# A change to a kernel

A Trainium2 kernel in raw Bass. Each change is traced through the code before it is run; then its result is given, and at the end why.

## The inputs

From the reference program:

~~~python
kernel_name = 'mk_decoder_preln_d1_seqx_r4_0d1588'
~~~

The reference program's inputs, by name, type and shape:

~~~text
x: float32 [4, 512, 256]
ctx_1024: float32 [4, 512, 256]
fside_Bx1xSxS2_0: float32 [4, 1, 512, 512]
L0_attn_Wq: float32 [256, 256]
L0_attn_Wk: float32 [256, 256]
L0_attn_Wv: float32 [256, 256]
L0_attn_q_gamma: float32 [16]
L0_attn_q_beta: float32 [16]
L0_attn_k_gamma: float32 [16]
L0_attn_k_beta: float32 [16]
L0_attn_Wo: float32 [256, 256]
L0_attn_bo: float32 [256]
L0_xattn_Wq: float32 [1024, 256]
L0_xattn_Wk: float32 [1024, 256]
L0_xattn_Wv: float32 [1024, 256]
L0_xattn_Wo: float32 [256, 1024]
L0_ffn_gate_w: float32 [256, 8]
L0_ffn_gate_up_w: float32 [8, 256, 1024]
L0_ffn_down_w: float32 [8, 512, 256]
~~~

## The kernel

This version passes the check below. Parts that the changes do not touch are left out, as marked.

~~~python
import math
from contextlib import ExitStack
import concourse.bass as bass
from concourse import mybir
F32 = mybir.dt.float32
F32R = mybir.dt.float32r
U32 = mybir.dt.uint32
I32 = mybir.dt.int32
ALU = mybir.AluOpType
ACT = mybir.ActivationFunctionType
AX = mybir.AxisListType
P = 128
EPS = 1e-5
BIG = 3.0e38
MASKED = -1.0e30
TOP = 2
RSQRT_BITS = float(0x5F3759DF)
def build(nc, x, ctx_in, fside, wqkv, head_affine, rope, wo1, bo, wq2, wk2, wv2, wo2, gate_w, gate_up_w, down_w, out):
    B, S, D = x.shape
    H = 16
    HD = D // H
    E2 = wq2.shape[1]
    HD2 = E2 // H
    T = S // P
    KD = D // P
    SLOT = 32
    GH = P // SLOT
# ... lines 28 to 31 left out
    F = F2 // 2
    FT = F // P
    NT = B * T
# ... lines 35 to 40 left out
    TILES = (B * S * TOP + NE * (P - 1)) // P
    TILES += TILES % 2
    SPARE_TILES = TILES - B * S * TOP // P
    REGION = B * S + P
    SPARE = NE * REGION
    ROWS = SPARE + SPARE_TILES * P
    xs_dram = nc.dram_tensor("xs_dram", [ROWS, D], F32, kind="Internal").ap()
    ys_dram = nc.dram_tensor("ys_dram", [TILES * P, D], F32, kind="Internal").ap()
    with ExitStack() as ctx:
        def sb(name, shape, dt=F32):
            return ctx.enter_context(nc.sbuf_tensor(name, shape, dt))
        bank = ctx.enter_context(nc.psum_tensor("bank", [P, 8, 512], F32))
# ... lines 53 to 60 left out
        with ExitStack() as att:
            def sa(name, shape, dt=F32):
                return att.enter_context(nc.sbuf_tensor(name, shape, dt))
# ... lines 64 to 84 left out
            with nc.sbuf_tensor("qkv", [P, T, 3 * D], F32) as qkv:
# ... lines 86 to 121 left out
            scattered = att.enter_context(nc.semaphore("scattered"))
            with nc.semaphore("loaded") as loaded, nc.semaphore("pool_set") as pool_set, \
                    nc.semaphore("tab") as tab, \
                    nc.sbuf_tensor("btmp", [P, T, 2 * GH, HD], F32) as btmp, nc.Block() as block:
                LOADS = 12
# ... lines 127 to 174 left out
                def _(dve):
                    dve.wait_ge(loaded, 16 * LOADS)
                    HH = HD // 2
# ... lines 178 to 212 left out
            def ln_pool(pool, steps, root):
                pool.wait_ge(steps, 2 * T + 1)
                nc.gpsimd.tensor_tensor(rstd[:], rstd[:], half_neg[:, 0:T], ALU.pow).then_inc(root, 1)
            QKV_PARTS = ((0, 2 * D), (2 * D, 3 * D))
            def f32(ap):
                return ap.bitcast(F32)
            with ExitStack() as stage:
                def sem(name):
                    return stage.enter_context(nc.semaphore(name))
                xn0 = stage.enter_context(nc.sbuf_tensor("xn0", [P, T, D], F32))
                xT0 = stage.enter_context(nc.sbuf_tensor("xT0", [P, KD, S], F32))
# ... lines 224 to 227 left out
                def _(sp):
                    sp.dma_start(xa[:], x_v[0]).then_inc(x_in, 16)
                @block.gpsimd
                def _(pool):
                    ln_pool(pool, steps, root)
                @block.vector
                def _(dve):
                    ln_vector(dve, xa, xn0, lambda t: dve.wait_ge(x_in, 16), lambda: None, steps, root, xn_ready)
                @block.tensor
                def _(pe):
                    for k in range(KD):
                        for t in range(T):
                            if k == 0:
                                pe.wait_ge(xn_ready, t + 1)
                            mm = nc.tensor.transpose(bank[:, k, t * P:(t + 1) * P], xn0[:, t, k * P:(k + 1) * P], ident[:])
                        mm.then_inc(produced, 1)
                    pe.wait_ge(evacuated, KD)
                    for n in range(2 * T):
                        t, (lo, hi) = n // 2, QKV_PARTS[n % 2]
                        if n >= 6:
                            pe.wait_ge(evacuated, KD + n - 5)
                        for k in range(KD):
                            mm = nc.tensor.matmul(bank[:, 2 + n % 6, 0:hi - lo], xT0[:, k, t * P:(t + 1) * P], w_qkv[:, k, lo:hi],
                                                  start=(k == 0), stop=(k == KD - 1))
                        mm.then_inc(produced, 1)
                @block.scalar
                def _(act):
                    for k in range(KD):
                        act.wait_ge(produced, k + 1)
                        nc.scalar.copy(xT0[:, k, :], bank[:, k, :]).then_inc(evacuated, 1)
                    for n in range(2 * T):
                        t, (lo, hi) = n // 2, QKV_PARTS[n % 2]
                        act.wait_ge(produced, KD + n + 1)
                        nc.scalar.copy(qkv[:, t, lo:hi], bank[:, 2 + n % 6, 0:hi - lo]).then_inc(evacuated, 1)
            nc.all_engine_barrier(sems_to_clear=range(x_in.num, evacuated.num + 1))
            LEAD, VALUES_LAG = 4, 9
            U = H * T
            S_BANK, T_BANK, O_BANK, J_BANK = 0, 3, 5, 7
            NPS = 5
            def scatter(n):
                t, j = divmod(n, TOP)
                nc.gpsimd.indirect_dma_start(
                    out=xs_dram, out_offset=bass.IndirectOffsetOnAxis(ap=batch_slot[:, j, t:t + 1], axis=0),
                    in_=xn[:, t, :], in_offset=None).then_inc(scattered, 16)
            class Soft:
                def __init__(self, sem, keys, mask, scale):
                    self.keys, self.mask, self.scale = keys, mask, scale
                    self.scored = sem("scored")
                    self.masked = sem("masked")
                    self.exped = sem("exped")
                    self.inverted = sem("inverted")
                    self.normed = sem("normed")
                    self.turned = sem("turned")
                    self.high = sem("high")
                    self.low = sem("low")
                    self.valued = sem("valued")
                def mask_scores(self, dve, u):
                    dve.wait_ge(self.scored, u + 1)
                    if u >= 3:
                        dve.wait_ge(self.exped, u - 2)
                    n = self.keys(u)
                    nc.vector.tensor_tensor_reduce(s_sb[:, u % 3, 0:n], bank[:, S_BANK + u % 3, 0:n], self.mask(u), -self.scale,
                                                   BIG, ALU.add, ALU.min, negmax[:, u:u + 1]).then_inc(self.masked, 1)
                def exp(self, act, u):
                    act.wait_ge(self.masked, u + 1)
                    if u >= NPS:
                        act.wait_ge(self.turned, u - NPS + 1)
                    n = self.keys(u)
                    nc.scalar.activation(p_sb[:, u % NPS, 0:n], s_sb[:, u % 3, 0:n], ACT.Exp, bias=negmax[:, u:u + 1],
                                         scale=-1.0, accum_out=psum_row[:, u:u + 1]).then_inc(self.exped, 1)
                def invert(self, dve, u):
                    dve.wait_ge(self.exped, u + 1)
                    nc.vector.reciprocal(pinv[:, u:u + 1], psum_row[:, u:u + 1]).then_inc(self.inverted, 1)
                def norm(self, pool, u):
                    pool.wait_ge(self.inverted, u + 1)
                    n = self.keys(u)
                    nc.gpsimd.tensor_scalar(p_sb[:, u % NPS, 0:n], p_sb[:, u % NPS, 0:n], pinv[:, u:u + 1], 1.0,
                                            ALU.mult, ALU.mult).then_inc(self.normed, 1)
                def turn(self, pe, u):
                    pe.wait_ge(self.normed, u + 1)
                    if u >= 2:
                        pe.wait_ge(self.low, u - 1)
                    for kt in range(self.keys(u) // P):
                        mm = nc.tensor.transpose(bank[:, T_BANK + u % 2, kt * P:(kt + 1) * P],
                                                 p_sb[:, u % NPS, kt * P:(kt + 1) * P], ident[:])
                    mm.then_inc(self.turned, 1)
                def halves(self, u, dst):
                    h, t = divmod(u, T)
                    n = self.keys(u) // P
                    return (dst[:, h % 2, 0:n, t * P:(t + 1) * P],
                            bank[:, T_BANK + u % 2, 0:n * P].rearrange("p (k q) -> p k q", k=n))
                def move_high(self, act, u):
                    act.wait_ge(self.turned, u + 1)
                    if u >= 2 * T:
                        act.wait_ge(self.valued, (u // T - 1) * T)
                    dst, src = self.halves(u, pH)
                    nc.scalar.copy(dst, src).then_inc(self.high, 1)
                def move_low(self, dve, u):
                    dve.wait_ge(self.high, u + 1)
                    dst, src = self.halves(u, pL)
                    nc.vector.tensor_tensor(dst, src, f32(self.halves(u, pH)[0]), ALU.subtract).then_inc(self.low, 1)
                def values(self, pe, n, stationary, rows, first_key_only):
                    h, kt = divmod(n, T)
                    if kt == 0:
                        pe.wait_ge(self.low, (h + 1) * T)
                    lo = kt * P if first_key_only else 0
                    for part in (pH, pL):
                        mm = nc.tensor.matmul(bank[0:rows, O_BANK + h % 2, lo:S], stationary(h, kt), part[:, h % 2, kt, lo:S],
                                              start=(kt == 0 and part is pH), stop=(kt == T - 1 and part is pL))
                    mm.then_inc(self.valued, 1)
            def self_attention():
                with ExitStack() as stage:
                    def sem(name):
                        return stage.enter_context(nc.semaphore("s_" + name))
                    def ss(name, shape, dt=F32):
                        return stage.enter_context(nc.sbuf_tensor(name, shape, dt))
                    v_pad = ss("v_pad", [P, T, H, SLOT], F32R)
                    tok = ss("tok", [P, T, 3, GH, SLOT], F32R)
                    qkT = ss("qkT", [P, 2, 3, S], F32R)
                    cen = ss("cen", [P, T, 2 * GH, HD])
                    tmp = ss("tmp", [P, T, 2 * GH, HD])
                    rq = ss("rq", [P, T, 2 * GH, HD])
                    hsum = ss("hsum", [P, T * 2 * GH])
                    hvar = ss("hvar", [P, T * 2 * GH])
                    hstd = ss("hstd", [P, T * 2 * GH])
                    first = c_in = sem("c_in")
                    m_in, v_high, v_low, rope_steps, first_low = sem("m_in"), sem("v_high"), sem("v_low"), sem("rope_steps"), sem("first_low")
                    split_high, split_low, qk_turned, qk_moved = sem("split_high"), sem("split_low"), sem("qk_turned"), sem("qk_moved")
                    soft = Soft(sem, lambda u: (u % T + 1) * P,
                                lambda u: causal[:, S - u % T * P:S - u % T * P + (u % T + 1) * P], SCALE1)
                    biased, stored = sem("biased"), sem("stored")
                    last = stored
                    block = stage.enter_context(nc.Block())
                    UG = GH * T
                    HH = HD // 2
                    NEWTON = [step + str(n) for n in range(3) for step in ("square", "times", "better")]
                    PARTS = ["sum", "center", "squares", "squares_sum", "variance", "shift", "guess", "half", *NEWTON,
                             "scale", "sin0", "sin1", "cos", "add", "beta"]
                    ROPE_UP_TO = {0: "sum", 1: "center", 2: "squares", 4: "guess", 5: "times0", 6: "better1", 7: "better2",
                                  8: "sin1", 9: "add", 10: "beta"}
                    SPLIT_AT, TURN_AT = 11, 13
                    BIAS_AT = 4
                    SCATTER_AT = {g * UG + 4 * n + 2: g * 2 + n for g in range(G1) for n in range(2)}
                    def turn_bank(g, a):
                        return J_BANK if g else O_BANK + a
                    def lower(engine, a):
                        side = slice(HD, 2 * HD) if a < 2 else slice(0, HD)
                        high = slice(0, HD) if a < 2 else slice(HD, 2 * HD)
                        return engine.tensor_tensor(tok[:, :, a, :, side], rq[:, :, min(a, 1) * GH:(min(a, 1) + 1) * GH, :],
                                                    f32(tok[:, :, a, :, high]), ALU.subtract)
                    def group(g):
                        return qkv[:, :, 2 * GH * HD * g:2 * GH * HD * (g + 1)]
                    @block.sync
                    def _(sp):
                        one = bass.ds(b, 1)
                        sp.dma_start(mb[:], m_v[one].rearrange("a p t d -> p (a t) d")).then_inc(m_in, 16)
                        sp.wait_ge(biased, T)
                        sp.dma_start(cb[:], c_v[one].rearrange("a p t d -> p (a t) d")).then_inc(c_in, 16)
                        sp.wait_ge(c_in, 16)
                        sp.wait_ge(m_in, 16)
                    @block.vector
                    def _(dve):
                        def rope(g, part):
                            k = PARTS.index(part)
                            if g or k:
                                dve.wait_ge(rope_steps, len(PARTS) * g + k)
                            x4 = group(g).rearrange("p t (h d) -> p t h d", d=HD)
                            flat = lambda a: a[:].rearrange("p t h d -> p (t h) d")
                            wide = lambda a: a[:, :, None].to_broadcast([P, T * 2 * GH, HD])
                            if part == "sum":
                                ins = nc.vector.tensor_reduce(hsum[:].rearrange("p (t h) -> p t h", t=T), x4, AX.X, ALU.add)
                            elif part == "center":
                                ins = nc.vector.scalar_tensor_tensor(cen[:].rearrange("p t h d -> p t h d"), wide(hsum).rearrange(
                                    "p (t h) d -> p t h d", t=T), -1.0 / HD, x4, ALU.mult, ALU.add)
                            elif part == "squares":
                                ins = nc.vector.tensor_tensor(tmp[:], cen[:], cen[:], ALU.mult)
                            elif part == "squares_sum":
# ... lines 405 to 407 left out
                            elif part == "shift":
                                ins = nc.vector.tensor_scalar(hstd[:].bitcast(I32), hvar[:].bitcast(I32), 1, None, ALU.logical_shift_right)
                            elif part == "guess":
                                ins = nc.vector.tensor_scalar(hstd[:].bitcast(I32), hstd[:].bitcast(I32), -1.0, RSQRT_BITS, ALU.mult, ALU.add)
                            elif part == "half":
                                ins = nc.vector.tensor_scalar(hvar[:], hvar[:], -0.5, None, ALU.mult)
                            elif part.startswith("square"):
                                ins = nc.vector.tensor_tensor(hsum[:], hstd[:], hstd[:], ALU.mult)
                            elif part.startswith("times"):
                                ins = nc.vector.tensor_tensor(hsum[:], hsum[:], hvar[:], ALU.mult)
                            elif part.startswith("better"):
                                ins = nc.vector.scalar_tensor_tensor(hstd[:], hsum[:], 1.5, hstd[:], ALU.add, ALU.mult)
                            elif part == "scale":
                                ins = nc.vector.tensor_tensor(flat(cen), flat(cen), wide(hstd), ALU.mult)
                            elif part in ("sin0", "sin1"):
                                half = int(part[-1])
                                cols = slice(half * HH, (half + 1) * HH)
                                ins = nc.vector.tensor_tensor(flat(tmp)[:, :, cols], flat(cen)[:, :, 1 - half:HD:2],
                                                              flat(gsin)[:, :, cols], ALU.mult)
                            elif part == "cos":
                                ins = nc.vector.tensor_tensor(cen[:], cen[:], gcos[:], ALU.mult)
                            elif part == "add":
                                ins = nc.vector.tensor_tensor(cen[:], cen[:], tmp[:], ALU.add)
                            else:
                                if g >= 2:
                                    dve.wait_ge(split_low, 3 * (g - 1))
                                ins = nc.vector.tensor_tensor(rq[:], cen[:], bsum[:], ALU.add)
                            ins.then_inc(rope_steps, 1)
                        for part in PARTS:
                            rope(0, part)
                        done = 0
                        for a in range(3):
                            dve.wait_ge(split_high, a // 2 + 1)
                            lower(nc.vector, a).then_inc(first_low, 1)
                        for i in range(U + LEAD + 1):
                            if i < U:
                                soft.mask_scores(dve, i)
                            if 1 <= i <= U:
                                soft.invert(dve, i - 1)
                            if LEAD + 1 <= i:
                                soft.move_low(dve, i - LEAD - 1)
                            g, k = divmod(i, UG)
                            if g < G1 - 1:
                                end = PARTS.index(ROPE_UP_TO[k]) + 1 if k in ROPE_UP_TO else done
                                for part in PARTS[done:end]:
                                    rope(g + 1, part)
                                done = end % len(PARTS)
                    @block.gpsimd
                    def _(pool):
                        v = qkv[:, :, 2 * D:3 * D].rearrange("p t (h d) -> p t h d", d=HD)
                        pool.wait_ge(v_high, 1)
                        for t in range(T):
                            nc.gpsimd.tensor_tensor(v_pad[:, t, :, HD:2 * HD], v[:, t], f32(v_pad[:, t, :, 0:HD]),
                                                    ALU.subtract).then_inc(v_low, 1)
                        for i in range(U + 1):
                            if i >= 1:
                                soft.norm(pool, i - 1)
                            if BIAS_AT <= i < BIAS_AT + T:
                                t = i - BIAS_AT
                                nc.gpsimd.tensor_tensor(xb[:, t, :], xa[:, t, :], b_o[:], ALU.add).then_inc(biased, 1)
                            g, k = divmod(i, UG)
                            if g < G1 - 1:
                                a = k - SPLIT_AT
                                if 0 <= a < 3:
                                    pool.wait_ge(split_high, 2 * (g + 1) + a // 2 + 1)
                                    lower(nc.gpsimd, a).then_inc(split_low, 1)
                            if i in SCATTER_AT:
                                scatter(SCATTER_AT[i])
                    @block.scalar
                    def _(act):
                        def split_upper(g):
                            act.wait_ge(rope_steps, len(PARTS) * (g + 1))
                            if g:
                                act.wait_ge(qk_turned, 3 * g)
                            nc.scalar.copy(tok[:, :, 0:2, :, 0:HD].rearrange("p t a h d -> p t (a h) d"), rq[:]).then_inc(split_high, 1)
                            nc.scalar.copy(tok[:, :, 2, :, HD:2 * HD], rq[:, :, GH:2 * GH, :]).then_inc(split_high, 1)
                        def move_qk(g, a):
                            act.wait_ge(qk_turned, 3 * g + a + 1)
                            if g >= 2:
                                act.wait_ge(soft.scored, UG * (g - 1))
                            nc.scalar.copy(qkT[:, g % 2, a, :], bank[:, turn_bank(g, a), :]).then_inc(qk_moved, 1)
                        def store(h):
                            g, i = divmod(h, GH)
                            act.wait_ge(soft.valued, T * (h + 1))
                            nc.scalar.copy(o1T[SLOT * i:SLOT * (i + 1), g, :], bank[0:SLOT, O_BANK + h % 2, :]).then_inc(stored, 1)
                        nc.scalar.copy(v_pad[:, :, :, 0:HD], qkv[:, :, 2 * D:3 * D].rearrange("p t (h d) -> p t h d", d=HD)
                                       ).then_inc(v_high, 1)
                        split_upper(0)
                        for a in range(3):
                            move_qk(0, a)
                        for i in range(U + VALUES_LAG + 1):
                            if i < U:
                                soft.exp(act, i)
                            if LEAD <= i < U + LEAD:
                                soft.move_high(act, i - LEAD)
                            g, k = divmod(i, UG)
                            if g < G1 - 1:
                                if k == SPLIT_AT:
                                    split_upper(g + 1)
                                if TURN_AT <= k < TURN_AT + 3:
                                    move_qk(g + 1, k - TURN_AT)
                            n = i - VALUES_LAG
                            if n >= 1 and n % T == 0:
                                store(n // T - 1)
                    @block.tensor
                    def _(pe):
                        def turn_qk(g, a):
                            if g == 0:
                                pe.wait_ge(first_low, a + 1)
                            else:
                                pe.wait_ge(split_low, 3 * (g - 1) + a + 1)
                                pe.wait_ge(qk_moved, 3 * g + a)
                            for t in range(T):
                                mm = nc.tensor.transpose(bank[:, turn_bank(g, a), t * P:(t + 1) * P],
                                                         f32(tok[:, t, a, :, :].rearrange("p h d -> p (h d)")), ident[:])
                            mm.then_inc(qk_turned, 1)
                        def scores(u):
                            h, t = divmod(u, T)
                            g, i = divmod(h, GH)
                            if u % UG == 0:
                                pe.wait_ge(qk_moved, 3 * (g + 1))
                            if u >= 3:
                                pe.wait_ge(soft.masked, u - 2)
                            part = slice(SLOT * i, SLOT * (i + 1))
                            n = max(soft.keys(u), 2 * P)
                            for k in (1, 2):
                                mm = nc.tensor.matmul(bank[:, S_BANK + u % 3, 0:n], qkT[part, g % 2, 0, t * P:(t + 1) * P],
                                                      qkT[part, g % 2, k, 0:n], start=(k == 1), stop=(k == 2))
                            mm.then_inc(soft.scored, 1)
                        for a in range(3):
                            turn_qk(0, a)
                        for i in range(U + VALUES_LAG):
                            if i < U:
                                scores(i)
                            if LEAD <= i < U + LEAD:
                                soft.turn(pe, i - LEAD)
                            n = i - VALUES_LAG
                            if n >= 0:
                                h = n // T
                                if n == 0:
                                    pe.wait_ge(v_low, T)
                                if n % T == 0 and h >= 2:
                                    pe.wait_ge(stored, h - 1)
                                soft.values(pe, n, lambda h, kt: v_pad[:, kt, h, :], SLOT, True)
                            g, k = divmod(i, UG)
                            if g < G1 - 1 and TURN_AT <= k < TURN_AT + 3:
                                turn_qk(g + 1, k - TURN_AT)
                nc.all_engine_barrier(sems_to_clear=range(first.num, last.num + 1))
            def project_pair(w, src, j, ks=range(KD)):
                for k in ks:
                    mm = nc.tensor.matmul(bank[:, J_BANK, :], w[:, k, j * P:(j + 1) * P], src[:, k, :],
                                          start=(k == 0), stop=(k == KD - 1))
                return mm
            LOWER, UPPER = slice(0, P // 2), slice(P // 2, P)
            def k_high(j, done):
                for i, part in enumerate((LOWER, UPPER)):
                    nc.scalar.copy(kH[part, j % 2, i, :], bank[part, J_BANK, :]).then_inc(done, 1)
            def k_low(j, done):
                for i, part in enumerate((LOWER, UPPER)):
                    nc.vector.tensor_tensor(kL[part, j % 2, :], bank[part, J_BANK, :], f32(kH[part, j % 2, i, :]),
                                            ALU.subtract).then_inc(done, 1)
            def k_twice(sp, j, done):
                for i, (src, dst) in enumerate(((LOWER, UPPER), (UPPER, LOWER))):
                    sp.dma_start(f32(kH[dst, j % 2, i, :]), f32(kH[src, j % 2, i, :])).then_inc(done, 16)
            def middle(v2s):
                with ExitStack() as stage:
                    def sem(name):
                        return stage.enter_context(nc.semaphore("m_" + name))
# ... lines 576 to 581 left out
                    VJ = 2 * T
                    @block.sync
                    def _(sp):
                        sp.wait_ge(k_is_high, 2)
                        k_twice(sp, 0, k_is_twice)
                        sp.wait_ge(k_is_twice, 32)
                    @block.gpsimd
                    def _(pool):
                        ln_pool(pool, steps, root)
# ... lines 591 to 620 left out
                    def v_half(n, side):
                        t, half = divmod(n, 2)
                        heads = H // 2
                        return v2s[:, t, half * heads:(half + 1) * heads, side * HD2:(side + 1) * HD2]
# ... lines 625 to 639 left out
                        def v_lower(n):
                            dve.wait_ge(v_high, n + 1)
                            nc.vector.tensor_tensor(v_half(n, 1), bank[:, 6 + n % 2, :].rearrange("p (h d) -> p h d", d=HD2),
                                                    f32(v_half(n, 0)), ALU.subtract).then_inc(v_low, 1)
# ... lines 644 to 656 left out
            def cross_attention(v2s):
                with ExitStack() as stage:
                    def sem(name):
                        return stage.enter_context(nc.semaphore("c_" + name))
                    def ss(name, shape, dt=F32):
                        return stage.enter_context(nc.sbuf_tensor(name, shape, dt))
# ... lines 663 to 667 left out
                    k_is_twice = [sem("k_twice0"), sem("k_twice1")]
                    soft = Soft(sem, lambda u: S, lambda u: mb[:, u % T, :], 1.0)
                    low_out, stored = sem("low_out"), sem("stored")
                    last = stored
                    block = stage.enter_context(nc.Block())
                    UG = GH2 * T
                    K_AT, Q_AT = 0, UG // 2
                    K_END, Q_END = K_AT + KD - 1, Q_AT + KD - 1
                    @block.sync
                    def _(sp):
                        sp.dma_start(xa[:], x_v[bass.ds(b_next, 1)].rearrange("a p t d -> p (a t) d")).then_inc(x_in, 16)
                        for j in range(1, G2):
                            sp.wait_ge(k_is_high, 2 * j)
                            k_twice(sp, j, k_is_twice[j % 2])
                        sp.wait_ge(x_in, 16)
                    @block.tensor
                    def _(pe):
                        def scores(u):
                            h, t = divmod(u, T)
                            j, i = divmod(h, GH2)
                            if u % UG == 0:
                                pe.wait_ge(q_low, 2 * (j + 1))
                                if j:
                                    pe.wait_ge(k_is_low, 2 * j)
                                    pe.wait_ge(k_is_twice[j % 2], 32 * ((j + 1) // 2))
                            if u >= 3:
                                pe.wait_ge(soft.masked, u - 2)
                            mine = (LOWER, UPPER)[i]
                            dst = bank[:, S_BANK + u % 3, :]
                            q = qS[:, j % 2, i, t * P:(t + 1) * P]
                            nc.tensor.matmul(dst, q, kH[:, j % 2, i, :], start=True, stop=False)
                            nc.tensor.matmul(dst, q[mine], kL[mine, j % 2, :], start=False, stop=True).then_inc(soft.scored, 1)
                        project_pair(w_q2, xT, 0).then_inc(q_made, 1)
                        for i in range(U + VALUES_LAG):
                            if i < U:
                                scores(i)
                            if LEAD <= i < U + LEAD:
                                soft.turn(pe, i - LEAD)
                            j, k = divmod(i, UG)
                            if j < G2 - 1 and K_AT <= k <= K_END:
                                if k == K_AT and j:
                                    pe.wait_ge(q_low, 2 * (j + 1))
                                mm = project_pair(w_k2, cT, j + 1, [k - K_AT])
                                if k == K_END:
                                    mm.then_inc(k_made, 1)
                            if j < G2 - 1 and Q_AT <= k <= Q_END:
                                if k == Q_AT:
                                    pe.wait_ge(k_is_low, 2 * (j + 1))
                                mm = project_pair(w_q2, xT, j + 1, [k - Q_AT])
                                if k == Q_END:
                                    mm.then_inc(q_made, 1)
                            n = i - VALUES_LAG
                            if n >= 0:
                                h = n // T
                                if n % T == 0 and h >= 2:
                                    pe.wait_ge(stored, h - 1)
                                soft.values(pe, n, lambda h, kt: v2s[:, kt, h, :], P, False)
                    @block.scalar
                    def _(act):
                        def q_upper(j):
                            act.wait_ge(q_made, j + 1)
                            if j >= 2:
                                act.wait_ge(soft.scored, UG * (j - 1))
                            for i, part in enumerate((LOWER, UPPER)):
                                nc.scalar.copy(qS[part, j % 2, i, :], bank[part, J_BANK, :]).then_inc(q_high, 1)
                        def k_upper(j):
                            act.wait_ge(k_made, j)
                            if j >= 2:
                                act.wait_ge(soft.scored, UG * (j - 1))
                            k_high(j, k_is_high)
                        def lower_out(h):
                            act.wait_ge(soft.valued, T * (h + 1))
                            if h:
                                act.wait_ge(stored, h)
                            nc.scalar.copy(out_low[:], bank[UPPER, O_BANK + h % 2, :]).then_inc(low_out, 1)
                        q_upper(0)
                        for i in range(U + VALUES_LAG + 1):
                            if i < U:
                                soft.exp(act, i)
                            if LEAD <= i < U + LEAD:
                                soft.move_high(act, i - LEAD)
                            j, k = divmod(i, UG)
                            if j < G2 - 1 and k == K_END:
                                k_upper(j + 1)
                            if j < G2 - 1 and k == Q_END:
                                q_upper(j + 1)
                            n = i - VALUES_LAG
                            if n >= 1 and n % T == 0:
                                lower_out(n // T - 1)
                    @block.vector
                    def _(dve):
                        def q_lower(j):
                            for i, (src, dst) in enumerate(((LOWER, UPPER), (UPPER, LOWER))):
                                dve.wait_ge(q_high, 2 * j + i + 1)
                                nc.vector.tensor_tensor(qS[dst, j % 2, i, :], bank[src, J_BANK, :], f32(qS[src, j % 2, i, :]),
                                                        ALU.subtract).then_inc(q_low, 1)
                        def k_lower(j):
                            dve.wait_ge(k_is_high, 2 * j)
                            k_low(j, k_is_low)
                        def store(h):
                            dve.wait_ge(low_out, h + 1)
                            nc.vector.tensor_tensor(o2T[(LOWER, UPPER)[h % 2], h // 2, :], bank[LOWER, O_BANK + h % 2, :],
                                                    out_low[:], ALU.add).then_inc(stored, 1)
                        q_lower(0)
                        for i in range(U + VALUES_LAG + 2):
                            if i < U:
                                soft.mask_scores(dve, i)
                            if 1 <= i <= U:
                                soft.invert(dve, i - 1)
                            if LEAD + 1 <= i < U + LEAD + 1:
                                soft.move_low(dve, i - LEAD - 1)
                            j, k = divmod(i, UG)
                            if j < G2 - 1 and k == K_END + 1:
                                k_lower(j + 1)
                            if j < G2 - 1 and k == Q_END + 1:
                                q_lower(j + 1)
                            n = i - VALUES_LAG - 1
                            if n >= 1 and n % T == 0:
                                store(n // T - 1)
                    @block.gpsimd
                    def _(pool):
                        for u in range(U):
                            soft.norm(pool, u)
                nc.all_engine_barrier(sems_to_clear=range(first.num, last.num + 1))
            def route():
                with ExitStack() as stage:
                    def sem(name):
                        return stage.enter_context(nc.semaphore("r_" + name))
                    xna = stage.enter_context(nc.sbuf_tensor("xna", [P, T, D], F32))
                    xTa = stage.enter_context(nc.sbuf_tensor("xTa", [P, KD, S], F32))
                    first = projected = sem("projected")
                    added, steps, root, xn_ready = sem("added"), sem("steps"), sem("root"), sem("xn_ready")
                    steps_a, root_a, xna_ready = sem("steps_a"), sem("root_a"), sem("xna_ready")
                    turned, moved, logits, picked, exped = sem("turned"), sem("moved"), sem("logits"), sem("picked"), sem("exped")
                    turned_a, moved_a, qkv_made, qkv_moved = sem("turned_a"), sem("moved_a"), sem("qkv_made"), sem("qkv_moved")
                    chosen_ready, ranked, slotted, saved = sem("chosen"), sem("ranked"), sem("slotted"), sem("saved")
                    last = saved
                    block = stage.enter_context(nc.Block())
                    ROUTER_BANK, RANK_BANK, TOTAL_BANK = 0, 1, 2
                    @block.sync
                    def _(sp):
                        sp.wait_ge(added, T)
                        sp.dma_start(out_b[bass.ds(b, 1)].rearrange("a p t d -> p (a t) d"), xb[:]).then_inc(saved, 16)
                        sp.wait_ge(saved, 16)
                    @block.gpsimd
                    def _(pool):
                        ln_pool(pool, steps_a, root_a)
                        ln_pool(pool, steps, root)
                    @block.tensor
                    def _(pe):
                        def turn(src, ready, done):
                            for k in range(KD):
                                for t in range(T):
                                    if k == 0:
                                        pe.wait_ge(ready, t + 1)
                                    mm = nc.tensor.transpose(bank[:, 4 + k, t * P:(t + 1) * P], src[:, t, k * P:(k + 1) * P], ident[:])
                                mm.then_inc(done, 1)
                        def project(n):
                            t, (lo, hi) = n // 2, QKV_PARTS[n % 2]
                            if n >= 2:
                                pe.wait_ge(qkv_moved, n - 1)
                            for k in range(KD):
                                mm = nc.tensor.matmul(bank[:, 6 + n % 2, 0:hi - lo], xTa[:, k, t * P:(t + 1) * P], w_qkv[:, k, lo:hi],
                                                      start=(k == 0), stop=(k == KD - 1))
                            mm.then_inc(qkv_made, 1)
                        for t in range(T):
# ... lines 834 to 837 left out
                            if t == 1:
                                turn(xna, xna_ready, turned_a)
                        pe.wait_ge(moved_a, KD)
                        for n in range(T):
                            project(n)
                        turn(xn, xn_ready, turned)
                        project(T)
                        pe.wait_ge(moved, KD)
# ... lines 846 to 857 left out
                    def _(act):
                        def move(n):
                            t, (lo, hi) = n // 2, QKV_PARTS[n % 2]
                            act.wait_ge(qkv_made, n + 1)
                            nc.scalar.copy(qkv[:, t, lo:hi], bank[:, 6 + n % 2, 0:hi - lo]).then_inc(qkv_moved, 1)
# ... lines 863 to 873 left out
                        for t in range(T):
                            nc.scalar.activation(ew[:, t, :], top[:, t, 0:TOP], ACT.Exp, bias=ntop[:, t:t + 1], scale=1.0
                                                 ).then_inc(exped, 1)
                        for n in range(T + 2, 2 * T):
# ... lines 878 to 887 left out
                        def step(ins):
                            nonlocal n
                            n += 1
                            ins.then_inc(picked, 1)
                            dve.wait_ge(picked, n)
# ... lines 893 to 927 left out
            with nc.Fori(0, B) as b:
                b_next = (b + 1) % B
                self_attention()
                with ExitStack() as cross:
                    v2s = cross.enter_context(nc.sbuf_tensor("v2s", [P, T, H, 2 * HD2], F32R))
# ... lines 933 to 935 left out
            with nc.semaphore("pad_steps") as pad_steps, nc.semaphore("pad_ready") as pad_ready, \
                    nc.semaphore("padded") as padded, nc.Block() as block:
                @block.vector
                def _(dve):
                    nc.vector.tensor_tensor(pad_f[:], used[:], region[:], ALU.add).then_inc(pad_steps, 1)
                    dve.wait_ge(pad_steps, 1)
                    nc.vector.tensor_scalar(pad_f[:], pad_f[:], lane[:], None, ALU.add).then_inc(pad_steps, 1)
                    dve.wait_ge(pad_steps, 2)
                    nc.vector.tensor_copy(pad_row[:], pad_f[:]).then_inc(pad_ready, 1)
                @block.gpsimd
                def _(pool):
                    for n in range(T * TOP):
                        scatter(n)
                    pool.wait_ge(pad_ready, 1)
                    pool.wait_ge(scattered, 16 * (SPARE_TILES + T * TOP * (B + 1)))
                    for e in range(NE):
                        pool.indirect_dma_start(
                            out=xs_dram, out_offset=bass.IndirectOffsetOnAxis(ap=pad_row[:, e:e + 1], axis=0),
                            in_=zeros[:], in_offset=None).then_inc(padded, 16)
                    pool.wait_ge(padded, 16 * NE)
        with ExitStack() as moe:
            def sm(name, shape, dt=F32):
                return moe.enter_context(nc.sbuf_tensor(name, shape, dt))
# ... lines 959 to 982 left out
            with ExitStack() as sems:
                def sem(name):
                    return sems.enter_context(nc.semaphore(name))
# ... lines 986 to 992 left out
                XT_BANK, GATE_BANK, UP_BANK, HT_BANK, DOWN_BANK = 0, 1, 3, 5, 6
                PAIRS = TILES // 2
# ... lines 995 to 1012 left out
                    def load(i, q):
                        row = pool.value_load(row_of[0:1, bass.ds(i, 1)], min_val=0, max_val=ROWS - P)
                        pool.dma_start(xs[:, q, :], xs_dram[bass.ds(row, P), :]).then_inc(loaded[q], 16)
# ... lines 1016 to 1022 left out
                def _(pe):
                    def turn(i, q):
                        pe.wait_ge(loaded[q], 16 * i)
                        for k in range(KD):
                            mm = nc.tensor.transpose(bank[:, XT_BANK, k * P:(k + 1) * P], xs[:, q, k * P:(k + 1) * P], ident[:])
                        mm.then_inc(turned, 1)
                    def expert(i):
                        return pe.value_load(expert_of[0:1, bass.ds(i, 1)], min_val=0, max_val=NE - 1)
                    def widen(q, e, first_bank, column, done):
                        for k in range(KD):
                            mm = nc.tensor.matmul(bank[:, first_bank + q, :], xsT[:, q, k * P:(k + 1) * P],
                                                  w_gu[:, bass.ds(e * KD + k, 1), column:column + F].rearrange("p a f -> p (a f)"),
                                                  start=(k == 0), stop=(k == KD - 1))
                        mm.then_inc(done, 1)
                    def turn_hidden(i, q):
                        pe.wait_ge(hidden, i + 2)
                        for f in range(FT):
                            mm = nc.tensor.transpose(bank[:, HT_BANK, f * P:(f + 1) * P], hid[:, q, f * P:(f + 1) * P], ident[:])
                        mm.then_inc(h_turned, 1)
                    def down(i, q, e):
                        pe.wait_ge(hidT_ready, i + 1)
                        pe.wait_ge(ys_ready, i + 1)
                        for f in range(FT):
                            mm = nc.tensor.matmul(bank[:, DOWN_BANK + q, 0:D], hidT[:, q, f * P:(f + 1) * P],
                                                  w_dn[:, bass.ds(e * FT + f, 1), :].rearrange("p a d -> p (a d)"),
                                                  start=(f == 0), stop=(f == FT - 1))
                        mm.then_inc(downed, 1)
                    pe.wait_ge(map_ready, 1)
                    turn(1, 0)
                    pe.wait_ge(xsT_ready, 1)
                    pe.wait_ge(w_in, 48)
                    e = expert(0)
                    widen(0, e, GATE_BANK, 0, gated)
                    turn(1, 1)
                    widen(0, e, UP_BANK, F, upped)
                    def tile_step(it, j, last=False):
                        i = 2 * it + j
                        q, r = j, 1 - j
                        e, e_next = expert(i), expert(i + 1)
                        pe.wait_ge(xsT_ready, i + 2)
                        widen(r, e_next, GATE_BANK, 0, gated)
                        turn_hidden(i, q)
                        if not last:
                            turn(it + 2, q)
                        widen(r, e_next, UP_BANK, F, upped)
                        down(i, q, e)
# ... lines 1069 to 1076 left out
                    def move_x(i, q):
                        act.wait_ge(turned, i + 1)
                        nc.scalar.copy(xsT[:, q, :], bank[:, XT_BANK, 0:KD * P]).then_inc(xsT_ready, 1)
                    def silu(i, q):
                        act.wait_ge(gated, i + 1)
                        act.wait_ge(hidden, i)
                        nc.scalar.activation(sil[:, q, :], bank[:, GATE_BANK + q, :], ACT.Silu).then_inc(silued, 1)
                    def move_y(it, j):
                        act.wait_ge(downed, 2 * it + j + 1)
                        act.wait_ge(stored[j], 16 * it + 16)
                        nc.scalar.copy(ys[:, j, :], bank[:, DOWN_BANK + j, 0:D]).then_inc(ys_ready, 1)
# ... lines 1088 to 1101 left out
                def _(dve):
                    n = 0
                    def step(ins):
                        nonlocal n
                        n += 1
                        ins.then_inc(map_steps, 1)
                        dve.wait_ge(map_steps, n)
                    LOG_P = P.bit_length() - 1
# ... lines 1110 to 1131 left out
                    def multiply(i, q):
                        dve.wait_ge(silued, i + 1)
                        dve.wait_ge(upped, i + 1)
                        nc.vector.tensor_tensor(hid[:, q, :], bank[:, UP_BANK + q, :], sil[:, q, :], ALU.mult).then_inc(hidden, 1)
                    def move_hidden(i, q):
                        dve.wait_ge(h_turned, i + 1)
                        nc.vector.tensor_copy(hidT[:, q, :], bank[:, HT_BANK, :]).then_inc(hidT_ready, 1)
# ... lines 1139 to 1155 left out
            RING = 4
            yg = sm("yg", [P, RING, TOP, D])
            with ExitStack() as sems:
                def sem(name):
                    return sems.enter_context(nc.semaphore(name))
# ... lines 1161 to 1164 left out
                def _(pool):
                    for t in range(NT):
                        if t >= RING:
                            pool.wait_ge(combined, TOP * (t - RING + 1))
                        for j in range(TOP):
                            pool.indirect_dma_start(
                                out=yg[:, t % RING, j, :], out_offset=None, in_=ys_dram,
                                in_offset=bass.IndirectOffsetOnAxis(ap=ys_row[:, j, t:t + 1], axis=0)).then_inc(gathered[t % RING], 16)
                @block.vector
                def _(dve):
                    for t in range(NT):
                        dve.wait_ge(gathered[t % RING], 16 * TOP * (t // RING + 1))
                        for j in range(TOP):
                            if j:
                                dve.wait_ge(combined, TOP * t + j)
                            nc.vector.scalar_tensor_tensor(x_all[:, t, :], yg[:, t % RING, j, :], share[:, t, j:j + 1],
                                                           x_all[:, t, :], ALU.mult, ALU.add).then_inc(combined, 1)
                @block.sync
                def _(sp):
                    for b in range(B):
                        sp.wait_ge(combined, TOP * T * (b + 1))
                        sp.dma_start(out_v[:, b * T:(b + 1) * T, :], x_all[:, b * T:(b + 1) * T, :]).then_inc(out_done, 16)
                    sp.wait_ge(out_done, 16 * B)
def kernel(x, ctx_1024, fside_Bx1xSxS2_0, L0_attn_Wq, L0_attn_Wk, L0_attn_Wv, L0_attn_q_gamma, L0_attn_q_beta,
# ... lines 1189 to 1194 left out
    B, S, D = x.shape
    HD = D // 16
    as_np = lambda a: np.ascontiguousarray(np.asarray(a))
    theta = np.arange(S)[:, None] * np.exp(-np.arange(0, HD, 2) / HD * math.log(10000.0))[None, :]
    cos, sin = np.repeat(np.cos(theta), 2, axis=1), np.repeat(np.sin(theta), 2, axis=1)
    sin[:, :HD // 2] *= -1.0
    rope = np.stack([cos, sin]).astype(np.float32)
    wo1 = np.repeat(as_np(L0_attn_Wo).T.reshape(16, 1, HD, D), 2, axis=1)
    wq, wk = (as_np(w).T.reshape(D, 4, D // 4) for w in (L0_attn_Wq, L0_attn_Wk))
# ... lines 1204 to 1214 left out
    args = [nc.dram_tensor(k, a.shape, mybir.dt.from_np(a.dtype), kind="ExternalInput").ap() for k, a in arrays.items()]
    args.append(nc.dram_tensor("out_dram", x.shape, F32, kind="ExternalOutput").ap())
# ... lines 1217 to 1219 left out
~~~

## The check

Each version is built for the chip and then run in the instruction-level simulator with its race detector on. The run must end, and the outputs must be finite and agree with the reference within bounds. A version can fail by a data race, a semaphore race, a deadlock, NaN or inf, wrong values, a read of memory that it has not written, or a refusal by the build. The simulator fills memory that was never written with NaN and refuses most reads of bytes that still belong to an earlier tile.

## Change 1, to the kernel above

~~~diff
--- before.py
+++ after.py
@@ -260,7 +260,7 @@
                         act.wait_ge(produced, KD + n + 1)
                         nc.scalar.copy(qkv[:, t, lo:hi], bank[:, 2 + n % 6, 0:hi - lo]).then_inc(evacuated, 1)
             nc.all_engine_barrier(sems_to_clear=range(x_in.num, evacuated.num + 1))
-            LEAD, VALUES_LAG = 4, 9
+            TURN_LAG, HIGH_LAG, LOW_LAG, VALUES_LAG = 4, 3, 4, 9
             U = H * T
             S_BANK, T_BANK, O_BANK, J_BANK = 0, 3, 5, 7
             NPS = 5
@@ -363,9 +363,9 @@
                     NEWTON = [step + str(n) for n in range(3) for step in ("square", "times", "better")]
                     PARTS = ["sum", "center", "squares", "squares_sum", "variance", "shift", "guess", "half", *NEWTON,
                              "scale", "sin0", "sin1", "cos", "add", "beta"]
-                    ROPE_UP_TO = {0: "sum", 1: "center", 2: "squares", 4: "guess", 5: "times0", 6: "better1", 7: "better2",
-                                  8: "sin1", 9: "add", 10: "beta"}
-                    SPLIT_AT, TURN_AT = 11, 13
+                    ROPE_UP_TO = {0: "sum", 1: "center", 2: "squares", 3: "guess", 4: "times1", 5: "better2", 6: "scale",
+                                  7: "sin1", 8: "cos", 9: "beta"}
+                    SPLIT_AT, TURN_AT = 10, 12
                     BIAS_AT = 4
                     SCATTER_AT = {g * UG + 4 * n + 2: g * 2 + n for g in range(G1) for n in range(2)}
                     def turn_bank(g, a):
@@ -439,13 +439,13 @@
                         for a in range(3):
                             dve.wait_ge(split_high, a // 2 + 1)
                             lower(nc.vector, a).then_inc(first_low, 1)
-                        for i in range(U + LEAD + 1):
+                        for i in range(U + LOW_LAG):
                             if i < U:
                                 soft.mask_scores(dve, i)
                             if 1 <= i <= U:
                                 soft.invert(dve, i - 1)
-                            if LEAD + 1 <= i:
-                                soft.move_low(dve, i - LEAD - 1)
+                            if i >= LOW_LAG:
+                                soft.move_low(dve, i - LOW_LAG)
                             g, k = divmod(i, UG)
                             if g < G1 - 1:
                                 end = PARTS.index(ROPE_UP_TO[k]) + 1 if k in ROPE_UP_TO else done
@@ -498,14 +498,14 @@
                         for i in range(U + VALUES_LAG + 1):
                             if i < U:
                                 soft.exp(act, i)
-                            if LEAD <= i < U + LEAD:
-                                soft.move_high(act, i - LEAD)
                             g, k = divmod(i, UG)
                             if g < G1 - 1:
                                 if k == SPLIT_AT:
                                     split_upper(g + 1)
                                 if TURN_AT <= k < TURN_AT + 3:
                                     move_qk(g + 1, k - TURN_AT)
+                            if HIGH_LAG <= i < U + HIGH_LAG:
+                                soft.move_high(act, i - HIGH_LAG)
                             n = i - VALUES_LAG
                             if n >= 1 and n % T == 0:
                                 store(n // T - 1)
@@ -539,8 +539,8 @@
                         for i in range(U + VALUES_LAG):
                             if i < U:
                                 scores(i)
-                            if LEAD <= i < U + LEAD:
-                                soft.turn(pe, i - LEAD)
+                            if TURN_LAG <= i < U + TURN_LAG:
+                                soft.turn(pe, i - TURN_LAG)
                             n = i - VALUES_LAG
                             if n >= 0:
                                 h = n // T
@@ -701,8 +701,8 @@
                         for i in range(U + VALUES_LAG):
                             if i < U:
                                 scores(i)
-                            if LEAD <= i < U + LEAD:
-                                soft.turn(pe, i - LEAD)
+                            if TURN_LAG <= i < U + TURN_LAG:
+                                soft.turn(pe, i - TURN_LAG)
                             j, k = divmod(i, UG)
                             if j < G2 - 1 and K_AT <= k <= K_END:
                                 if k == K_AT and j:
@@ -744,8 +744,8 @@
                         for i in range(U + VALUES_LAG + 1):
                             if i < U:
                                 soft.exp(act, i)
-                            if LEAD <= i < U + LEAD:
-                                soft.move_high(act, i - LEAD)
+                            if HIGH_LAG <= i < U + HIGH_LAG:
+                                soft.move_high(act, i - HIGH_LAG)
                             j, k = divmod(i, UG)
                             if j < G2 - 1 and k == K_END:
                                 k_upper(j + 1)
@@ -774,8 +774,8 @@
                                 soft.mask_scores(dve, i)
                             if 1 <= i <= U:
                                 soft.invert(dve, i - 1)
-                            if LEAD + 1 <= i < U + LEAD + 1:
-                                soft.move_low(dve, i - LEAD - 1)
+                            if LOW_LAG <= i < U + LOW_LAG:
+                                soft.move_low(dve, i - LOW_LAG)
                             j, k = divmod(i, UG)
                             if j < G2 - 1 and k == K_END + 1:
                                 k_lower(j + 1)
~~~

### Trace

1. The hunks, in order.
- Constants: `LEAD` gives way to `TURN_LAG, HIGH_LAG, LOW_LAG, VALUES_LAG = 4, 3, 4, 9`.
- Self, tables: `ROPE_UP_TO` is respread over k = 0..9, and `SPLIT_AT, TURN_AT = 10, 12` (was 11, 13). Touched, among others: `tok`, `rq`, `qkT`, bank 7.
- Self, vector: `move_low(i - 4)` instead of `i - 5`; the loop is `range(U + LOW_LAG)`.
- Self, scalar: `move_high(i - 3)` instead of `i - 4`, now after `split_upper`/`move_qk`.
- Self, tensor: `turn(i - 4)`, unchanged in value.
- Cross, tensor: the same turn. Cross, scalar: `move_high(i - 3)`, same position. Cross, vector: `move_low(i - 4)`.
No buffer, semaphore, shape or operand is new.

2. Sizes. `bank` is 8 x 512, and `xT0[:, k, :]` of width S is copied from one bank, so S = 512 and T = 4, U = 64. `2 * D` columns go into one bank; D = 256 gives HD = 16, SLOT = 32, GH = 4, UG = 16, KD = 2, G1 = 4. In cross, bank halves of 64 rows per head give GH2 = 2 and UG = 8, hence K_END = 1, Q_AT = 4, Q_END = 5.

3. Is the rope table complete? PARTS has 8 + 9 + 6 = 23 entries. The ends are: sum 1, center 2, squares 3, guess 7, times1 13, better2 17, scale 18, sin1 20, cos 21, beta 23. They rise at every k from 0 to 9. At k = 9 `done = end % len(PARTS)` returns to 0, and k = 10..15 have no entry, so `end = done` and nothing is issued. Each part still waits for `rope_steps` of the part before it, which orders same-engine reads after writes. Complete.

4. Could `split_upper(g+1)` at k = 10 precede rq? It opens with `act.wait_ge(rope_steps, len(PARTS) * (g + 1))` for its own group, so it follows beta, issued by the vector engine at k = 9. It writes `tok` after `qk_turned` reaches 3 per earlier group. Beta for rope group 2 or 3 waits `split_low >= 3 * (g - 1)`, so the Pool reads of the older rq are finished; those waited on `split_high`, so the scalar reads are finished too. Rope group 1's beta follows vector `lower`, which waited for both copies of group 0. Closed.

5. Transposes and moves at k = 12..14. Pool's `lower` runs at k = 10, 11, 12; `turn_qk` at 12, 13, 14 waits `split_low >= 3 * (g - 1) + a + 1` and `qk_moved >= 3 * g + a`, so bank 7 is drained before it is refilled. `move_qk` waits `qk_turned`, and from group 2 on `scored >= UG * (g - 1)`, already reached by k = 12 of the preceding group. `scores` at the next group waits `qk_moved >= 3 * (g + 1)`. Data ordering holds wherever the trips fall.

6. Does the early `move_high` deadlock self attention? Scalar trip i now waits `turned >= i - 2`, made by `turn(i - 3)` in tensor trip i + 1, one trip ahead. Tensor trip i + 1 up to that turn needs:
- `masked >= i - 1`: vector trip i - 2.
- `normed >= i - 2`: `norm(i - 3)`, Pool trip i - 2, after `invert(i - 3)` in vector trip i - 2.
- `low >= i - 4`: `move_low(i - 5)`, vector trip i - 1, which needs `move_high(i - 5)` from scalar trip i - 2.
Nothing there needs scalar trip i's tail. Tensor trip i must also end: among its waits, `values(i - 9)` at kt 0 needs `low` of unit i - 6, vector trip i - 2; the `stored` wait needs scalar trip i - 4.

7. Vector trip i waits, in `move_low(i - 4)`, for scalar trip i - 1. That needs `turn(i - 4)` in tensor trip i, whose `scores(i)` needs only the mask of unit i - 3. `mask_scores(i)` is issued before the wait. First trip: i = 4, unit 0, scalar trip 3, tensor trip 4; `norm(0)` is long done. No cycle.

8. Does the reordering on the scalar queue matter? At i = 12, `move_qk(1, 0)` waits for the end of tensor trip 12. That trip needs `turn(8)`, with `low >= 7`: `move_low(6)` in vector trip 10, `move_high(6)` in scalar trip 9. It also needs Pool trip 10, whose `lower` awaits `split_upper(1)` of scalar trip 10, placed before that trip's `move_high(7)`. `move_high(9)` behind `move_qk` is not required. Closed.

9. Could `move_high` overwrite pH while it is still being read? For u = 4h it waits `valued >= (h - 1) * 4`, so n up to 4h - 5 is finished, in tensor trip u + 4. The scalar wait sits in trip u + 3. Tensor trip u + 4 runs `turn(u)` and then `values(u - 5)`, a kt = 3 step with no `low` wait. For u = 8: valued 4, n = 3, tensor trip 12; reachable by step 8. `move_low` follows `high`, so pL inherits the protection. The pair is then read by `values` only after `low >= (h + 1) * T`.

10. T_BANK 3 and 4: `turn(u)` waits `low >= u - 1`, which is after both readers of unit u - 2; `move_low` waits `high`, so scalar and vector never read one bank together. The Trainium skill's PSUM page says two engines on one bank and quadrant collide, reads included; these waits exclude it. Exp's p_sb slot still waits `turned >= u - 4`.

11. Cross: the same chain plus projections. Scalar trip k = 1 does `move_high` (tensor trip k = 2) before `k_upper`; tensor first needs `k_is_low` at k = 4, from vector trip 2, after scalar trip 1. Scalar k = 5 waits tensor k = 6, which needs no new q. Scalar k = 7 waits tensor k = 0 of the next pair, where `scores` waits `q_low >= 2 * (j + 1)`: `q_lower` in vector k = 6, after `q_upper` in scalar k = 5. Both lie behind the blocked trip. No cycle.

12. Cross pH wait: u = 4h falls on tensor trips with k = 4 or k = 0, where `values` comes after the projection. At k = 4 the project wait needs scalar k = 1, while scalar is blocked at k = 3. At k = 0 `q_low` needs scalar k = 5, while scalar is blocked at k = 7. `lower_out(h)` at scalar 4h + 13 needs `store(h - 1)` at vector 4h + 10, which needs `lower_out(h - 1)` at scalar 4h + 9. All behind.

13. Tails. Self vector ends at i = 67 with `move_low(63)`; scalar trip 66 does `move_high(63)`, tensor trip 67 `turn(63)`; the final `store` is at scalar trip 73. Cross bounds `U + LOW_LAG` and `U + HIGH_LAG` also cover 0..63 once each. No printed use of `LEAD` remains; some cross_attention lines are left out.

14. The riskiest new access is `move_high` at trip u + 3 refilling pH; `act.wait_ge(self.valued, (u // T - 1) * T)` orders it, and step 9 shows that it can be met. Since every moved operation keeps its waits and no cycle was found, the forecast is that this version passes.

Verdict before the run: it passes the check (chance of passing: 94 in 100).

### Result

The version passed the check.

## Why change 1 passed

A near version deadlocked:

~~~text
DeadlockException: Deadlock detected!
simulate(): machine quiescent with 8 timeline(s) still parked — deadlock:
  Core 0: PE waits for ACT, ACT waits for PE.
  The program has branches, so an instruction said to be still to come may never run.
  Core 0: PE is stuck at I-1751 (EventSemaphore, just before kernel.py:534): s_qk_moved (Sem119) is 5 and must be >= 6. ACT I-1156 (TensorCopy, kernel.py:488) adds 1 on each pass of its loop, and ACT is stuck in that loop at I-1243; 11 more instructions would add to it.
[cut]
~~~

From that version to this one:

~~~diff
--- before.py
+++ after.py
@@ -364,7 +364,7 @@
                     PARTS = ["sum", "center", "squares", "squares_sum", "variance", "shift", "guess", "half", *NEWTON,
                              "scale", "sin0", "sin1", "cos", "add", "beta"]
-                    ROPE_UP_TO = {0: "sum", 1: "center", 2: "squares", 4: "guess", 5: "times0", 6: "better1", 7: "better2",
-                                  8: "sin1", 9: "add", 10: "beta"}
-                    SPLIT_AT, TURN_AT = 11, 13
+                    ROPE_UP_TO = {0: "sum", 1: "center", 2: "squares", 3: "guess", 4: "times1", 5: "better2", 6: "scale",
+                                  7: "sin1", 8: "cos", 9: "beta"}
+                    SPLIT_AT, TURN_AT = 10, 12
                     BIAS_AT = 4
                     SCATTER_AT = {g * UG + 4 * n + 2: g * 2 + n for g in range(G1) for n in range(2)}
@@ -499,6 +499,4 @@
                             if i < U:
                                 soft.exp(act, i)
-                            if HIGH_LAG <= i < U + HIGH_LAG:
-                                soft.move_high(act, i - HIGH_LAG)
                             g, k = divmod(i, UG)
                             if g < G1 - 1:
@@ -507,4 +505,6 @@
                                 if TURN_AT <= k < TURN_AT + 3:
                                     move_qk(g + 1, k - TURN_AT)
+                            if HIGH_LAG <= i < U + HIGH_LAG:
+                                soft.move_high(act, i - HIGH_LAG)
                             n = i - VALUES_LAG
                             if n >= 1 and n % T == 0:
~~~

The deciding rule comes from the code: a scalar trip must not wait for a tensor turn that itself sits behind a later instruction of that scalar trip. With `HIGH_LAG` 3 and `TURN_LAG` 4, `move_high(12)` in scalar trip 15 waits `turned >= 13`, made by `turn(12)` in tensor trip 16. In that trip `scores(16)` runs first and waits `qk_moved >= 3 * (g + 1)` = 6.

In the near version `TURN_AT` is 13, so `move_qk(1, 2)`, the sixth increment, falls in scalar trip 15, behind `move_high(12)`. The message fits: PE is stuck with s_qk_moved at 5, needing 6, and ACT waits for PE. Which ACT wait is I-1243 is not printed; likely `act.wait_ge(self.turned, u + 1)` of `move_high(12)`.

Here `TURN_AT` 12 puts `move_qk(1, 2)` in trip 14, and a trip that has a `move_qk` issues it before its `move_high`. By the printed code either difference alone breaks this cycle; neither alone was run. The earlier split is fed by the compressed `ROPE_UP_TO`, with beta at k = 9 and `SPLIT_AT` 10.

The kernel before the change also had `TURN_AT` 13 with `move_high` first. Its lag of 4 protected it: scalar trip 15 did `move_high(11)`, which needs only `turn(11)` in tensor trip 15.

On a chip. No chip run of this version is shown, and a pass in the simulator leaves that open.

The trace in hindsight. Step 6 came closest: it set scalar trip i against tensor trip i + 1. Its list of what that trip needs omits `pe.wait_ge(qk_moved, 3 * (g + 1))`, due when i + 1 is 16, 32 or 48. Its conclusion survives because the sixth, ninth and twelfth moves fall in scalar trips 14, 30 and 46, before the trips 15, 31 and 47 that wait.

Step 7 is false: "whose `scores(i)` needs only the mask of unit i - 3". At i = 16, 32 and 48 it also needs `qk_moved` at 6, 9 and 12.

Step 8 runs only trip 12 and `move_qk(1, 0)`, so the handoff from `move_qk(1, 2)` to `scores(16)` was never tested, and step 14 names the pH refill as the riskiest access instead. Step 13 leaves open whether left-out lines use `LEAD`; the pass settles that doubt for this build.

To carry over. When a software-pipelined stage moves one trip earlier on an engine, list every wait that its producer's trip meets before the awaited instruction, those taken only at a group's first unit included, and check that no increment they need comes later on the moved engine.
